# A change to a kernel

A Trainium2 kernel in raw Bass. Each change is traced through the code before it is run; then its result is given, and at the end why.

## The inputs

From the reference program:

~~~python
kernel_name = 'mk_macaron_d2_jaxref_r8_f5cf4f'
~~~

The reference program's inputs, by name, type and shape:

~~~text
L0_attn_x: float32 [16, 256, 128]
L0_attn_Wqa: float32 [128, 64]
L0_attn_Wqb: float32 [64, 128]
L0_attn_Wkva: float32 [128, 32]
L0_attn_Wkvb: float32 [32, 64]
L0_attn_Wout: float32 [128, 128]
L0_attn_bout: float32 [128]
L0_ffn_w_gate: float32 [352, 128]
L0_ffn_w_up: float32 [352, 128]
L0_ffn_w_down: float32 [128, 352]
L1_attn_Wqkv: float32 [128, 384]
L1_attn_bqkv: float32 [384]
L1_attn_Wout: float32 [128, 128]
L1_attn_bout: float32 [128]
L1_ffn_router_w: float32 [8, 128]
L1_ffn_w_gate: float32 [8, 128, 512]
L1_ffn_w_up: float32 [8, 128, 512]
L1_ffn_w_down: float32 [8, 512, 128]
~~~

## The kernel

This version passes the check below. Parts that the changes do not touch are left out, as marked.

~~~python
from contextlib import ExitStack
import numpy as np
import concourse.bass as bass
from concourse import mybir
F32 = mybir.dt.float32
BF16 = mybir.dt.bfloat16
I32 = mybir.dt.int32
ALU = mybir.AluOpType
ACT = mybir.ActivationFunctionType
AX = mybir.AxisListType
P = 128
D = 128
B, S = 16, 256
NT = B * S // P
EPS = 1e-5
I0 = 352
BLK = 16
NBX, NBH = D // BLK, I0 // BLK
HC = [(0, 128), (128, 128), (256, 96)]
EXPO, HALF = 0x7F800000, 0x00400000
BINADE, BASE = 2.0 ** 23 / 12, 2.0 ** 23 * 2 / 3
MAGIC = 1.5 * 2.0 ** 22
NUDGE = 1.0 - 2.0 ** -22
H, DH = 16, 8
SL = 64
QL, KVL = 64, 32
NEG = -1e30
NE, FF = 8, 512
FC = FF // P
GT = 4
NG = NT // GT
RING = 4
NS = 72
UN = 24
TABLES = P + 2 * P + 3 * 384
NL = NS + RING
assert NS % UN == 0 and UN % RING == 0 and NS >= (2 * NT * P + NE * (P - 1)) // P
CR = 2
ROUND = 1.5 * 2.0 ** 23
def ds(start, n):
    return slice(start, start + n) if isinstance(start, int) else bass.ds(start, n)
class Chain:
    def __init__(self, eng, sem):
        self.eng, self.sem, self.base, self.n = eng, sem, 0, 0
    def did(self, ins):
        ins.then_inc(self.sem, 1)
        self.n += 1
    def settle(self):
        self.wait_ge(self.sem, self.base + self.n)
    def wait_ge(self, sem, value):
        self.eng.wait_ge(sem, value)
    def run(self, ins):
        self.did(ins)
        self.settle()
    def enter(self, i, per_pass):
        self.start = self.base + self.n
        self.base, self.n, self.per_pass = self.start + i * per_pass, 0, per_pass
    def leave(self, passes):
        assert self.n == self.per_pass, (self.n, self.per_pass)
        self.base, self.n = self.start + passes * self.per_pass, 0
def quantise(nc, ch, src, t, cols, free=None, read=None):
    c = slice(*cols)
    b = slice(cols[0] // BLK, cols[1] // BLK)
# ... lines 64 to 66 left out
    v = nc.vector
    ch.run(v.tensor_reduce(amax, blocks, AX.X, ALU.max, apply_absolute_value=True))
    if free:
        ch.wait_ge(*free)
    ch.run(v.tensor_scalar(scale, amax, 1.0 / 6.0, 1e-12, ALU.mult, ALU.max))
    ch.run(v.reciprocal(inv, scale))
    ch.run(v.tensor_scalar(inv, inv, NUDGE * 2.0 ** 22, None, ALU.mult))
    last = v.tensor_tensor(xn.rearrange("p (n k) -> p n k", k=BLK), blocks,
                           inv.unsqueeze(2).broadcast_to([P, nb, BLK]), ALU.mult)
# ... lines 76 to 78 left out
    else:
        ch.run(last)
    ch.run(v.tensor_scalar(mg.bitcast(I32), xn.bitcast(I32), 0x7FFFFFFF, None, ALU.bitwise_and))
    ch.run(v.tensor_scalar(mg, mg, MAGIC, None, ALU.max))
    return v.scalar_tensor_tensor(xn, xn, 2.0 ** -22, mg, ALU.mult, ALU.add)
def split_bias(v, ch, k):
    ch.did(v.memset(k.bias[:, :], 0.0))
    ch.run(v.tensor_copy(k.bpart[:, :], k.bload[:, :]))
    ch.did(v.tensor_copy(k.bias[0:1, :], k.bpart[0:1, :]))
    ch.run(v.tensor_tensor(k.bload[:, :], k.bload[:, :], k.bpart[:, :], ALU.subtract))
    ch.run(v.tensor_copy(k.bpart[:, :], k.bload[:, :]))
    ch.did(v.tensor_copy(k.bias[32:33, :], k.bpart[32:33, :]))
    ch.run(v.tensor_tensor(k.bload[:, :], k.bload[:, :], k.bpart[:, :], ALU.subtract))
    return v.tensor_copy(k.bias[64:65, :], k.bload[64:65, :])
QD = 6
def dequantise(nc, out, t, cols, minus, done):
    c = slice(*cols)
    b = slice(cols[0] // BLK, cols[1] // BLK)
    nb = (cols[1] - cols[0]) // BLK
    q = t["mg"][:, c]
    nc.gpsimd.tensor_tensor(q, t["xn"][:, c], t["mg"][:, c], ALU.subtract).then_inc(minus[0], 1)
    nc.gpsimd.wait_ge(*minus)
    nc.gpsimd.tensor_tensor(out[:, c].rearrange("p (n k) -> p n k", k=BLK), q.rearrange("p (n k) -> p n k", k=BLK),
                            t["scale"][:, b].unsqueeze(2).broadcast_to([P, nb, BLK]), ALU.mult).then_inc(done, 1)
class Stats:
    def __init__(self, k):
        self.k = k
        self.var = k.sem("variances_ready")
        self.std = k.sem("square_roots_ready")
        self.ready = k.sem("statistics_ready")
# ... lines 109 to 125 left out
    def scalar(self, eng, phase):
        k = self.k
        eng.wait_ge(self.var, phase + 1)
        k.nc.scalar.activation(k.std[:, :], k.veps[:, :], ACT.Sqrt).then_inc(self.std, 1)
def bn_stats(k, tile):
    return k.nc.vector.bn_stats(k.bn[:, ds(tile, 1), :], k.X[:, ds(tile, 1), :])
def normalise(k, tile, out):
    return k.nc.vector.tensor_scalar(out, k.X[:, ds(tile, 1), :], k.mean[:, ds(tile, 1)],
                                     k.rstd[:, ds(tile, 1)], ALU.subtract, ALU.mult)
class Ffn:
    N = NT // 2
    STEPS, FIRST = N + 5, 4
    HID = 2 * D
    def __init__(self, k, run):
        self.k, self.run = k, run
        self.x0 = run * self.N
        self.q0 = run * (self.N + 2)
        self.s_xn = k.sem("ffn_xn")
        self.s_xn_read = k.sem("ffn_xn_read")
        self.s_sq = k.sem("ffn_squares")
        self.s_rounded = k.sem("ffn_rounded")
        self.s_xq = k.sem("ffn_xq")
        self.s_hq = k.sem("ffn_hq")
        self.s_xqT_ps = k.sem("ffn_xqT_ps")
        self.s_xqT = k.sem("ffn_xqT")
        self.s_gu_ps = k.sem("ffn_gu_ps")
        self.s_silu = k.sem("ffn_silu")
        self.s_h = k.sem("ffn_h")
        self.s_hqT_ps = k.sem("ffn_hqT_ps")
        self.s_hqT = k.sem("ffn_hqT")
        self.s_y_ps = k.sem("ffn_y_ps")
        self.s_added = k.sem("ffn_added")
    def has(self, i):
        return not isinstance(i, int) or 0 <= i < self.N
    def later(self, i, n=1):
        return self.run or not isinstance(i, int) or i >= n
    def walk(self, eng, fn, ch=None, per=0):
        for z in range(self.FIRST):
            fn(z, z % 2)
# ... lines 165 to 174 left out
    def vector(self, eng, ch):
        k, v = self.k, self.k.nc.vector
        x0, q0, HID = self.x0, self.q0, self.HID
        def quantised(z, p):
# ... lines 179 to 187 left out
            if h:
                eng.wait_ge(self.s_h, x0 + z - 1)
            ch.run(v.tensor_reduce(amax, blocks, AX.X, ALU.max, apply_absolute_value=True))
            if x and self.later(z, 2):
# ... lines 192 to 200 left out
        def fn(z, p):
# ... lines 202 to 211 left out
            if self.has(z - 1):
                eng.wait_ge(self.s_silu, x0 + z)
                v.tensor_tensor(k.fxh[1 - p][:, HID:k.FW].rearrange("p (a b) -> p a b", a=2), k.sg[:, :, :],
                                k.PS[:, 2:4, 0:I0], ALU.mult).then_inc(self.s_h, 1)
        self.walk(eng, fn, ch, 5)
    def add(self, eng, i):
        k, v = self.k, self.k.nc.vector
        eng.wait_ge(self.s_y_ps, self.x0 + i + 1)
        v.scalar_tensor_tensor(k.X[:, ds(2 * i, 2), :], k.PS[:, 7, 0:256].rearrange("p (a b) -> p a b", a=2),
                               0.5, k.X[:, ds(2 * i, 2), :], ALU.mult, ALU.add).then_inc(self.s_added, 1)
        eng.wait_ge(self.s_added, self.x0 + i + 1)
        for j in range(2):
            bn_stats(k, 2 * i + j)
# ... lines 225 to 227 left out
        def dequantised(c, p):
            b = slice(c.start // BLK, c.stop // BLK)
            mg = k.fmg[p][:, c]
            return g.tensor_tensor(k.xhq[:, c].rearrange("p (n k) -> p n k", k=BLK), mg.rearrange("p (n k) -> p n k", k=BLK),
                                   k.fscale[:, p, b].unsqueeze(2).broadcast_to([P, b.stop - b.start, BLK]), ALU.mult)
        def fn(z, p):
            x, h = self.has(z), self.has(z - 2)
            if x or h:
                eng.wait_ge(self.s_rounded, q0 + z + 1)
            if x:
                if self.later(z):
                    eng.wait_ge(self.s_xqT_ps, x0 + z)
                dequantised(slice(0, HID), p).then_inc(self.s_xq, 1)
            if h:
                if self.later(z - 2):
                    eng.wait_ge(self.s_hqT_ps, x0 + z - 2)
                dequantised(slice(HID, k.FW), p).then_inc(self.s_hq, 1)
        self.walk(eng, fn)
    def tensor(self, eng):
        k, t = self.k, self.k.nc.tensor
        x0, HID = self.x0, self.HID
        def fn(z, p):
# ... lines 250 to 266 left out
            if x:
                eng.wait_ge(self.s_xqT, x0 + z + 1)
                if self.later(z):
                    eng.wait_ge(self.s_h, x0 + z)
                for j in range(2):
                    for w, bank in ((0, 0), (1, 2)):
# ... lines 273 to 285 left out
    def scalar(self, eng):
        k, s = self.k, self.k.nc.scalar
        x0, q0, HID = self.x0, self.q0, self.HID
        def normalised(i, p):
            for j in range(2):
                ins = s.activation(k.fxh[p][:, j * D:(j + 1) * D], k.X[:, ds(2 * i + j, 1), :].squeeze(1), ACT.Identity,
                                   bias=k.nmr[:, ds(2 * i + j, 1)], scale=k.rstd[:, ds(2 * i + j, 1)])
            ins.then_inc(self.s_xn, 1)
        eng.wait_ge(self.k.sem("statistics_ready"), self.phase + 1)
        normalised(0, 0)
        normalised(1, 1)
        def squared(z, p):
            if self.has(z) or self.has(z - 2):
                c = slice(0 if self.has(z) else HID, k.FW if self.has(z - 2) else HID)
                eng.wait_ge(self.s_xn_read, q0 + z + 1)
                if self.has(z) and self.later(z, 2):
                    eng.wait_ge(self.s_xq, x0 + z - 1)
                if self.has(z - 4) or (self.has(z - 2) and self.run):
                    eng.wait_ge(self.s_hq, x0 + z - 3)
                s.activation(k.fmg[p][:, c], k.fxn[p][:, c], ACT.Square, scale=BINADE ** 0.5).then_inc(self.s_sq, 1)
        squared(0, 0)
        def fn(z, p):
            if self.has(z):
                eng.wait_ge(self.s_xqT_ps, x0 + z + 1)
                if self.later(z):
                    eng.wait_ge(self.s_gu_ps, x0 + z)
                s.activation(k.xqT[:, :], k.PS[:, 4, 0:256], ACT.Copy).then_inc(self.s_xqT, 1)
                if not isinstance(z, int) or z + 2 < self.N:
                    eng.wait_ge(self.s_xn_read, q0 + z + 1)
                    normalised(z + 2, p)
            squared(z + 1, 1 - p)
            if self.has(z):
                eng.wait_ge(self.s_gu_ps, x0 + z + 1)
                if self.later(z):
                    eng.wait_ge(self.s_h, x0 + z)
                s.activation(k.sg[:, :, :], k.PS[:, 0:2, 0:I0], ACT.Silu).then_inc(self.s_silu, 1)
            if self.has(z - 2):
                eng.wait_ge(self.s_hqT_ps, x0 + z - 1)
                if self.later(z - 2):
                    eng.wait_ge(self.s_y_ps, x0 + z - 2)
                s.activation(k.hqT[:, :, 0:2, :].rearrange("p a b c -> p a (b c)"), k.PS[:, 5:7, 0:256], ACT.Copy)
                s.activation(k.hqT[0:96, :, 2, :], k.PS[0:96, 5:7, 256:384], ACT.Copy).then_inc(self.s_hqT, 1)
        self.walk(eng, fn)
class Attention:
    def __init__(self, k, run, low_rank):
        self.k, self.low, self.run = k, low_rank, run
        self.b0 = run * B
        name = "attn"
        self.ORDER = self.LOW_ORDER if low_rank else self.FULL_ORDER
        self.KH = 8 if low_rank else H
        self.KP = self.KH * SL // P
        self.GV = 4 if low_rank else H
        self.W = D + (self.KH + self.GV) * DH
        self.NK0 = P if low_rank else S
        self.scale = DH ** -0.5 if low_rank else float(np.float32(1.0 / np.sqrt(D)))
        self.s_xn = k.sem(name + "_xn")
        self.s_xnT_ps = k.sem(name + "_xnT_ps")
        self.s_xnT = k.sem(name + "_xnT")
        self.s_low_ps = k.sem(name + "_low_ps")
        self.s_low = k.sem(name + "_low")
        self.s_proj_ps = k.sem(name + "_proj_ps")
        self.s_r = k.sem(name + "_r")
        self.s_v = k.sem(name + "_v")
        self.s_rope = k.sem(name + "_rope")
        self.s_split_q = k.sem(name + "_split_q")
        self.s_split_k = k.sem(name + "_split_k")
        self.s_kT = k.sem(f"attn_kT{run}")
        self.s_qT = k.sem(f"attn_qT{run}")
        self.s_go = k.sem("attn_go")
        self.s_nat_ps = k.sem(name + "_nat_ps")
        self.s_nat_read = k.sem(name + "_nat_read")
        self.s_m = k.sem(name + "_m")
        self.s_mT_ps = k.sem(name + "_mT_ps")
        self.s_mrow = k.sem(name + "_mrow")
        self.s_mput = k.sem(f"attn_mput{run}")
        self.s_s_ps = k.sem(name + "_s_ps")
        self.s_p = k.sem(name + "_p")
        self.s_pv = k.sem(name + "_pv")
        self.s_kept = k.sem(name + "_kept")
        self.s_seen = k.sem(name + "_seen")
        self.s_heads = k.sem(name + "_heads")
        self.s_back_ps = k.sem(name + "_back_ps")
        self.s_o = k.sem(name + "_o")
        self.s_oT_ps = k.sem(name + "_oT_ps")
        self.s_oT = k.sem(name + "_oT")
        self.s_y_ps = k.sem(name + "_y_ps")
        self.s_added = k.sem(name + "_added")
        self.s_pool = k.sem(name + "_pool")
        self.before, self.bank, self.cleared = None, 2, None
    LOW_ORDER = [(2, "split", 1), (5, "s", 7), (3, "nat", 2), (5, "pv", 2), (3, "nat", 3), (3, "nat", 4),
# ... lines 376 to 380 left out
    FULL_ORDER = [(5, "back"), (5, "norm"), (4, "s", 2), (3, "nat", 6), (3, "nat", 7), (4, "s", 3), (5, "oT"),
# ... lines 382 to 386 left out
    BUFFERED = ("xT", "proj", "s", "nat", "back")
    SMALL = ("low", "mT", "oT", "y")
    STEPS, FIRST, PASSES = B + 5, 7, 3
    def read(self, name, a, b):
        return {"s": (self.s_p, 8 * b + a + 1), "nat": (self.s_nat_read, 8 * b + a + 1),
                "back": (self.s_o, b + 1), "xT": (self.s_xnT, b + 1),
                "proj": (self.s_r, b + 1), "low": (self.s_low, b + 1), "mT": (self.s_mrow, b + 1),
                "oT": (self.s_oT, b + 1), "y": (self.s_added, b + 1)}[name]
    def users(self, t, names):
        for stage, name, *arg in self.ORDER:
            if name in names and (name != "low" or self.low):
                if not isinstance(t, int) or 0 <= t - stage - self.b0 < B:
                    yield name, arg[0] if arg else 0, t - stage
    def walk(self, eng, fn, ch=None, per=0):
        turn = 0
        def step(t, phase):
# ... lines 403 to 434 left out
    def later(b, n=1):
        return not isinstance(b, int) or b >= n
    def nat_cols(self):
        return [(S, P), (0, S)] if self.low else [(0, S), (S, S)]
    def s_cols(self):
        return [(P, 0, S), (0, P, P)] if self.low else [(0, 0, S), (S, 0, S)]
    def masks(self, transposed):
        k, two = self.k, lambda x: x.rearrange("p (b c) -> p b c", b=2)
        if not self.low:
            return [(lambda b: b[:, P:P + 192], k.band[:, 0:192]), (lambda b: b[:, 192:384], k.band[:, 192:384])]
        if transposed:
            return [(lambda b: two(b[:, 0:2 * P])[:, :, 0:64], two(k.causal_s[:, 0:P])),
                    (lambda b: b[:, 0:2 * P], k.causal_s[:, P:3 * P])]
        return [(lambda b: b[:, P:3 * P], k.causal_n[:, 0:2 * P]),
                (lambda b: two(b[:, P:3 * P])[:, :, 64:P], two(k.causal_n[:, 2 * P:3 * P]))]
    def masked(self, t, transposed):
        k = self.k
        for e, (cols, table) in enumerate(self.masks(transposed)):
            for u in range(2):
                rows = slice(SL * u, SL * u + SL)
                last = t.matmul(cols(k.PS[:, self.bank + u, :]), k.eye2[rows, e, :], table[rows], start=False,
                                stop=e == 1, skip_group_check=True)
        return last
    def tensor(self, eng):
        k, t = self.k, self.k.nc.tensor
        KP = self.KP
        eng.wait_ge(self.s_pool, self.run + 1)
        def fn(name, a, b, p):
            if self.before:
                eng.wait_ge(*self.before)
            if self.cleared:
                eng.wait_ge(*self.cleared)
# ... lines 467 to 471 left out
            elif name == "low" and self.low:
                eng.wait_ge(self.s_xnT, b + 1)
                t.matmul(k.PS[0:QL + KVL, 1, 0:S], k.wa[:, :], k.xnT[:, :], start=True,
                         stop=True).then_inc(self.s_low_ps, 1)
            elif name == "proj":
                if self.low:
# ... lines 478 to 558 left out
    def scalar(self, eng):
        k, s = self.k, self.k.nc.scalar
        def fn(name, a, b, p):
            if name == "xT":
                eng.wait_ge(self.s_xnT_ps, b + 1)
                if self.later(b):
                    eng.wait_ge(self.s_low_ps if self.low else self.s_proj_ps, b)
                s.activation(k.xnT[:, :], k.PS[:, self.bank, 0:S], ACT.Copy).then_inc(self.s_xnT, 1)
            elif name == "low" and self.low:
                eng.wait_ge(self.s_low_ps, b + 1)
                if self.later(b):
                    eng.wait_ge(self.s_proj_ps, b)
                s.activation(k.low[:, :], k.PS[0:QL + KVL, 1, 0:S], ACT.Copy).then_inc(self.s_low, 1)
            elif name == "proj":
                eng.wait_ge(self.s_proj_ps, b + 1)
                if self.later(b):
                    eng.wait_ge(self.s_split_q, b)
                    eng.wait_ge(self.s_split_k, b)
                    eng.wait_ge(self.s_v, b)
                s.activation(k.r0[:, :, 0:self.W], k.PS[:, self.bank:self.bank + 2, 0:self.W],
                             ACT.Copy).then_inc(self.s_r, 1)
            elif name == "mT":
                eng.wait_ge(self.s_mT_ps, b + 1)
                if self.later(b, self.b0 + 1):
                    eng.wait_ge(self.s_mput, 64 * (b - self.b0))
                s.activation(k.mrow[:, :], k.PS[0:32, 1, 0:P].bitcast(BF16), ACT.Copy).then_inc(self.s_mrow, 1)
            elif name == "s":
                eng.wait_ge(self.s_s_ps, 8 * b + a + 1)
                if a % 2 == 0 and (a >= 4 or self.later(b)):
                    eng.wait_ge(self.s_pv, 4 * b + a // 2 - 1)
                w = S + self.NK0
                s.activation(k.pt[:, a % 4, :, 0:w], k.PS[:, self.bank:self.bank + 2, 0:w], ACT.Exp,
                             scale=self.scale).then_inc(self.s_p, 1)
            elif name == "evac":
                eng.wait_ge(self.s_pv, 4 * b + 2 * a + 2)
                if a == 0 and self.later(b):
                    eng.wait_ge(self.s_back_ps, b)
                s.activation(k.heads[:, 2 * a:2 * a + 2, :], k.PS[:, 0, :].rearrange("p (g t) -> p g t", g=2),
                             ACT.Copy).then_inc(self.s_heads, 1)
            elif name == "oT":
                eng.wait_ge(self.s_oT_ps, b + 1)
                if self.later(b):
                    eng.wait_ge(self.s_y_ps, b)
                s.activation(k.oT[:, :], k.PS[:, 1, 0:S], ACT.Copy).then_inc(self.s_oT, 1)
        self.walk(eng, fn)
# ... lines 604 to 689 left out
    def gpsimd(self, eng, ch):
        k, g = self.k, self.k.nc.gpsimd
        KH, GV = self.KH, self.GV
# ... lines 693 to 696 left out
        def copy(out, x):
            return g.tensor_tensor(out, x, k.gone[:, :].unsqueeze(2).unsqueeze(3).broadcast_to(list(x.shape)), ALU.mult)
# ... lines 699 to 704 left out
        def fn(name, a, b, p):
            if name == "split" and a == 0:
# ... lines 707 to 719 left out
                g.tensor_tensor(ks[:, :, :, 1, :], dk, ks[:, :, :, 0, :], ALU.subtract).then_inc(self.s_split_k, 1)
            elif name == "stk" and a == 0:
                eng.wait_ge(self.s_r, b + 1)
                if self.later(b, 3):
                    eng.wait_ge(self.s_pv, 4 * (b - 2))
                copy(k.v[p][:, :, 0:GV, 0:DH], rv).then_inc(self.s_v, 1)
            elif name == "s" and not self.low:
                eng.wait_ge(self.s_p, 8 * b + a + 1)
                eng.sem_inc(self.s_seen, 1)
# ... lines 729 to 754 left out
class Moe:
    def __init__(self, k, name, run, last):
        self.k, self.run, self.last = k, run, last
        self.s_xn = k.sem(name + "_xn")
        self.s_xnT_ps = k.sem(name + "_xnT_ps")
        self.s_xnT = k.sem(name + "_xnT")
        self.s_lg_ps = k.sem(name + "_lg_ps")
        self.s_lg = k.sem(name + "_lg")
        self.s_e = k.sem(name + "_e")
        self.s_mask = k.sem(name + "_mask")
        self.s_rank_ps = k.sem(name + "_rank_ps")
        self.s_hot = k.sem(name + "_hot")
        self.s_list_ps = k.sem(name + "_list_ps")
        self.s_eq = k.sem(name + "_eq")
        self.s_part = k.sem(name + "_part")
        self.s_eid = k.sem(name + "_eid")
        self.s_list = k.sem(name + "_list")
        self.s_xT_ps = k.sem(name + "_xT_ps")
        self.s_xT = k.sem(name + "_xT")
        self.s_gate_ps = k.sem(name + "_gate_ps")
        self.s_silu = k.sem(name + "_silu")
        self.s_up_ps = k.sem(name + "_up_ps")
        self.s_h = k.sem(name + "_h")
        self.s_wst = k.sem(name + "_wst")
        self.s_y_ps = k.sem(name + "_y_ps")
        self.s_y = k.sem(name + "_y")
        self.s_half = k.sem(name + "_half")
        self.s_added = k.sem(name + "_added")
        self.s_stored = k.sem(name + "_stored")
        self.s_scaled = k.sem(name + "_scaled")
        self.ld0, self.st0 = run * 16 * (NS // RING + 1), run * 16 * (NS // RING)
        self.ga0 = run * 16 * (NG // RING)
        self.s_ld = [k.sem(f"moe_loaded_{i}") for i in range(RING)]
        self.s_st = [k.sem(f"moe_stored_{i}") for i in range(RING)]
        self.s_ga = [k.sem(f"moe_gathered_{i}") for i in range(RING)]
    def tensor(self, eng):
        k, t = self.k, self.k.nc.tensor
        def transposes(g):
            eng.wait_ge(self.s_xn, g + 1)
            if g >= 4:
                eng.wait_ge(self.s_xnT, g - 3)
            for j in range(GT):
                last = t.transpose(k.PS[:, g % 4, j * P:(j + 1) * P], k.xng[g][:, j, :], k.ident[:, :])
            last.then_inc(self.s_xnT_ps, 1)
        def logits(g):
            eng.wait_ge(self.s_xnT, g + 1)
            for j in range(GT):
                o = (g * GT + j) * NE
                last = t.matmul(k.PS[:, 4, o:o + NE], k.xnTg[g % 4][:, j * P:(j + 1) * P], k.rw[:, :],
                                start=True, stop=True)
            last.then_inc(self.s_lg_ps, 1)
        transposes(0)
# ... lines 807 to 811 left out
        eng.wait_ge(self.s_mask, 1)
        t.matmul(k.PS[:, 5, 0:NT * NE], k.before[:, :], k.chosen[:, :], start=True, stop=True)
        t.matmul(k.PS[:, 6, 0:NT * NE], k.onesb[:, :], k.chosen[:, :], start=True, stop=True).then_inc(self.s_rank_ps, 1)
        for g in range(NG):
            eng.wait_ge(self.s_hot, g + 1)
            eng.wait_ge(self.s_part, g + 1)
            for i in range(2 * GT):
                last = t.matmul(k.PS[:, 7, 0:2 * NL], k.hotb[:, g % 2, i, :], k.hota[:, g % 2, i, :],
                                start=g + i == 0, stop=g == NG - 1 and i == 2 * GT - 1, skip_group_check=True)
            last.then_inc(self.s_list_ps, 1)
        eng.sem_inc(self.s_y_ps, CR)
        eng.wait_ge(self.s_eid, 1)
        def expert(n):
            return t.value_load(k.eid[0:1, ds(n, 1)], min_val=0, max_val=NE - 1)
        def xT(n, r, before, back):
            eng.wait_ge(self.s_ld[r], self.ld0 + 16 * before + 16)
            if back:
                eng.wait_ge(self.s_xT, n - 1)
            t.transpose(k.PS[:, 7 * (r % 2), 0:P], k.xs[:, r, 0:D], k.ident[:, :]).then_inc(self.s_xT_ps, 1)
        def up(n, p, w):
            if w == 0:
                eng.wait_ge(self.s_xT, n + 1)
                eng.wait_ge(self.s_wst, n + 1)
                eng.wait_ge(self.s_silu, n - 1 + CR)
            else:
                eng.wait_ge(self.s_h, n - 1 + CR)
            for c in range(FC):
                last = t.matmul(k.PS[:, 1 + 2 * p + w, c * P:(c + 1) * P],
                                k.wst[:, 1 - p, w, c * P:(c + 1) * P], k.xTs[:, p, :],
                                start=True, stop=True)
            last.then_inc((self.s_gate_ps, self.s_up_ps)[w], 1)
        xT(0, 0, 0, False)
        xT(1, 1, 0, False)
        up(0, 0, 0)
        up(0, 0, 1)
        with eng.Fori(0, NS // UN) as m:
            e = expert(UN * m)
            for u in range(UN):
                i, p = UN * m + u, u % 2
                up(i + 1, 1 - p, 0)
                up(i + 1, 1 - p, 1)
                xT(i + 2, (u + 2) % RING, UN // RING * m + (u + 2) // RING, True)
                e1 = expert(i + 1) if u + 1 < UN else None
                eng.wait_ge(self.s_h, i + 1 + CR)
                eng.wait_ge(self.s_y, i + CR)
                for c in range(FC):
                    last = t.matmul(k.PS[:, 6, 0:D], k.hs[:, p, c * P:(c + 1) * P], k.wdn[:, ds(e, 1), c, :].squeeze(1),
                                    start=c == 0, stop=c == FC - 1)
                last.then_inc(self.s_y_ps, 1)
                e = e1
    def scalar(self, eng):
        k, s = self.k, self.k.nc.scalar
        for g in range(NG):
            eng.wait_ge(self.s_xnT_ps, g + 1)
            if g >= 4:
                eng.wait_ge(self.s_lg_ps, g - 3)
            s.activation(k.xnTg[g % 4], k.PS[:, g % 4, :], ACT.Copy).then_inc(self.s_xnT, 1)
        eng.wait_ge(self.s_lg, 1)
        s.activation(k.ex[:, :, :], k.lg[:, :, :], ACT.Exp).then_inc(self.s_e, 1)
        for g in range(NG):
            eng.wait_ge(self.s_eq, g + 1)
            if g >= 2:
                eng.wait_ge(self.s_list_ps, g - 1)
            for r in range(2):
                rows = slice(r * GT, r * GT + GT)
                last = s.activation(k.hota[:, g % 2, rows, NL:2 * NL], k.eqa[:, g % 2, rows, :], ACT.Copy,
                                    scale=k.lists[:, P + NL + r:P + NL + r + 1])
            last.then_inc(self.s_part, 1)
        eng.sem_inc(self.s_silu, CR)
        def weights(n, p, back):
            e = s.value_load(k.eid[0:1, ds(n, 1)], min_val=0, max_val=NE - 1)
            if back:
                eng.wait_ge(self.s_up_ps, n - 1)
            s.activation(k.wst[:, 1 - p, :, :], k.wgu[:, :, ds(e, 1), :].squeeze(2), ACT.Copy).then_inc(self.s_wst, 1)
        def xT(n, p, back):
            eng.wait_ge(self.s_xT_ps, n + 1)
            if back:
                eng.wait_ge(self.s_up_ps, n - 1)
            s.activation(k.xTs[:, p, :], k.PS[:, 7 * p, 0:P], ACT.Copy).then_inc(self.s_xT, 1)
        def silu(n, p):
            eng.wait_ge(self.s_gate_ps, n + 1)
            eng.wait_ge(self.s_h, n - 1 + CR)
            s.activation(k.sgs[:, p, :], k.PS[:, 1 + 2 * p, :], ACT.Silu).then_inc(self.s_silu, 1)
        eng.wait_ge(self.s_eid, 1)
        weights(0, 0, False)
        eng.wait_ge(self.s_list_ps, NG)
        weights(1, 1, False)
        xT(0, 0, False)
        xT(1, 1, False)
        silu(0, 0)
        with eng.Fori(0, NS // RING) as m:
            for u in range(RING):
                i, p = RING * m + u, u % 2
                silu(i + 1, 1 - p)
                weights(i + 2, p, True)
                xT(i + 2, p, True)
        for g in range(NG):
            eng.wait_ge(self.s_ga[g % RING], self.ga0 + 16 * (g // RING) + 16)
            for j in range(GT):
                for r in range(2):
                    y, t = k.yr[:, g % RING, j, r, :], g * GT + j
                    last = s.activation(y, y, ACT.Copy, scale=k.wt[:, r, t:t + 1])
            last.then_inc(self.s_scaled, 1)
    def vector(self, eng, ch):
        k, v = self.k, self.k.nc.vector
        for s, n in ((self.s_h, CR), (self.s_y, CR)):
            eng.sem_inc(s, n)
        for g in range(NG):
            for j in range(GT):
                last = normalise(k, g * GT + j, k.xng[g][:, j, :])
            last.then_inc(self.s_xn, 1)
        eng.wait_ge(self.s_lg_ps, NG)
        ends = self.route(eng, ch)
        def hot(g, u):
            if not isinstance(g, int):
                eng.wait_ge(self.s_list_ps, g - 1)
            at, n = ds(g * GT, GT), [P, 2, GT, NL]
            hotb, eqa, tiles = (x[:, u, :, :].rearrange("p (r j) c -> p r j c", r=2) for x in (k.hotb, k.eqa, k.hota))
            iota = k.iotab[:, :].unsqueeze(1).unsqueeze(1)
            tile = k.iotab[:, ds(g * GT + 2, GT)].unsqueeze(1).unsqueeze(3).broadcast_to(n)
            v.tensor_tensor(eqa, iota[:, :, :, 0:NL].broadcast_to(n), k.qab[:, :, at].unsqueeze(3).broadcast_to(n),
                            ALU.is_equal).then_inc(self.s_eq, 1)
            v.tensor_tensor(hotb, iota.broadcast_to([P, 2, GT, P]),
                            k.qb[:, :, at].unsqueeze(3).broadcast_to([P, 2, GT, P]), ALU.is_equal)
            eng.wait_ge(self.s_eq, g + 1)
            v.tensor_tensor(tiles[:, :, :, 0:NL], eqa, tile, ALU.mult).then_inc(self.s_hot, 1)
        hot(0, 0)
        hot(1, 1)
        with eng.Fori(1, NG // 2) as m:
            for u in range(2):
                hot(2 * m + u, u)
        self.experts(eng, ch, ends)
        eng.wait_ge(self.s_list_ps, NG)
        ch.run(v.tensor_copy(k.low_part[:, :], k.PS[:, 7, NL:2 * NL]))
        ch.run(v.scalar_tensor_tensor(k.row[:, :], k.PS[:, 7, 0:NL], 2.0 * P, k.low_part[:, :], ALU.mult, ALU.add))
        ch.run(v.tensor_tensor(k.dst[:, :], k.row[:, :], k.lists[:, P:P + NL], ALU.max))
        v.tensor_scalar(k.src[:, :], k.dst[:, :], 1, None, ALU.logical_shift_right).then_inc(self.s_list, 1)
        def h(n, p):
            eng.wait_ge(self.s_silu, n + 1 + CR)
            eng.wait_ge(self.s_up_ps, n + 1)
            eng.wait_ge(self.s_y_ps, n - 1 + CR)
            v.tensor_tensor(k.hs[:, p, :], k.sgs[:, p, :], k.PS[:, 2 + 2 * p, :], ALU.mult).then_inc(self.s_h, 1)
        def tiles(m):
            for u in range(RING):
                i, p = RING * m + u, u % 2
                h(i + 1, 1 - p)
                eng.wait_ge(self.s_y_ps, i + 1 + CR)
                if not isinstance(m, int) or self.run:
                    eng.wait_ge(self.s_st[u], self.st0 + 16 * m)
                v.tensor_copy(k.ys[:, u, :], k.PS[:, 6, 0:D]).then_inc(self.s_y, 1)
        h(0, 0)
        tiles(0)
        with eng.Fori(1, NS // RING) as m:
            tiles(m)
        for g in range(NG):
            eng.wait_ge(self.s_scaled, g + 1)
            tiles = k.X[:, g * GT:(g + 1) * GT, :]
            for r, sem in ((0, self.s_half), (1, self.s_added)):
                v.tensor_tensor(tiles, tiles, k.yr[:, g % RING, :, r, :], ALU.add).then_inc(sem, 1)
                eng.wait_ge(sem, g + 1)
            if not self.last:
                for j in range(GT):
                    bn_stats(k, g * GT + j)
    def route(self, eng, ch):
        k, v = self.k, self.k.nc.vector
        lg, ex, oh, kk = k.lg[:, :, :], k.ex[:, :, :], k.oh, k.key[:, :, :]
        def bc(x):
            return x.unsqueeze(2).broadcast_to([P, NT, NE])
        logits = k.PS[:, 4, 0:NT * NE].rearrange("p (t e) -> p t e", e=NE)
        ch.run(v.tensor_reduce(k.mx[:, :], logits, AX.X, ALU.max))
        v.tensor_tensor(lg, logits, bc(k.mx[:, :]), ALU.subtract).then_inc(self.s_lg, 1)
        eng.wait_ge(self.s_e, 1)
        iota = k.iota[:, :].unsqueeze(1).broadcast_to([P, NT, NE])
        src = ex
        for r in range(2):
# ... lines 987 to 997 left out
        ch.run(v.reciprocal(k.mx[:, :], k.mx[:, :]))
        ch.run(v.tensor_scalar(k.mx[:, :], k.mx[:, :], 0.5, None, ALU.mult))
        for r in range(2):
            ch.did(v.tensor_tensor(k.wt[:, r, :], k.top[:, r, :], k.mx[:, :], ALU.mult))
        eng.wait_ge(self.s_rank_ps, 1)
        a, b = k.ex, k.ex2
        tot = k.lg[:, :, :]
        ch.did(v.tensor_copy(tot, k.PS[:, 6, 0:NT * NE].rearrange("p (t e) -> p t e", e=NE)))
        ch.run(v.tensor_copy(a[:, :, :], k.PS[:, 6, 0:NT * NE].rearrange("p (t e) -> p t e", e=NE)))
        d = 1
        while d < NT:
            ch.did(v.tensor_copy(b[:, 0:d, :], a[:, 0:d, :]))
            ch.run(v.tensor_tensor(b[:, d:, :], a[:, d:, :], a[:, 0:NT - d, :], ALU.add))
            a, b, d = b, a, 2 * d
        nt, e0, e1 = k.small[:, 0, :], k.small[:, 1, :], k.small[:, 2, :]
        ch.run(v.tensor_scalar(nt, a[:, NT - 1, :], P - 1.0, 1.0 / P, ALU.add, ALU.mult))
        ch.run(v.tensor_scalar(nt, nt, -(0.5 - 1.0 / 256), ROUND, ALU.add, ALU.add))
        ch.run(v.tensor_scalar(nt, nt, ROUND, None, ALU.subtract))
        ch.run(v.tensor_copy(e0, nt))
        for d in (1, 2, 4):
            ch.did(v.tensor_copy(e1[:, 0:d], e0[:, 0:d]))
            ch.run(v.tensor_tensor(e1[:, d:], e0[:, d:], e0[:, 0:NE - d], ALU.add))
            e0, e1 = e1, e0
        ch.run(v.tensor_tensor(e1, e0, nt, ALU.subtract))
        ch.run(v.tensor_scalar(e1, e1, float(P), None, ALU.mult))
        s = a[:, :, :]
        ch.run(v.tensor_tensor(s, s, tot, ALU.subtract))
        ch.run(v.tensor_tensor(s, s, k.PS[:, 5, 0:NT * NE].rearrange("p (t e) -> p t e", e=NE), ALU.add))
        ch.run(v.tensor_tensor(s, s, e1.unsqueeze(1).broadcast_to([P, NT, NE]), ALU.add))
        for r in range(2):
            ch.run(v.tensor_tensor(kk, s, oh[:, r, :, :], ALU.mult))
            ch.run(v.tensor_reduce(k.top[:, r, :], kk, AX.X, ALU.add))
        ch.run(v.tensor_scalar(k.qa[:, :, :], k.top[:, :, :], 1.0 / P, -(0.5 - 1.0 / 256), ALU.mult, ALU.add))
        ch.run(v.tensor_scalar(k.qa[:, :, :], k.qa[:, :, :], ROUND, None, ALU.add))
        ch.did(v.tensor_scalar(k.qab[:, :, :], k.qa[:, :, :], ROUND, None, ALU.subtract))
        ch.run(v.tensor_scalar(k.qa[:, :, :], k.qa[:, :, :], ROUND, None, ALU.subtract))
        ch.run(v.scalar_tensor_tensor(k.qb[:, :, :], k.qa[:, :, :], -1.0 * P, k.top[:, :, :], ALU.mult, ALU.add))
        return e0
    def experts(self, eng, ch, e0):
        k, v = self.k, self.k.nc.vector
        ends = e0[0:1, :].unsqueeze(1).broadcast_to([1, NS + 2, NE])
        tile = k.tiles[0:1, :].unsqueeze(2).broadcast_to([1, NS + 2, NE])
        ch.run(v.tensor_tensor(k.cmp[0:1, :, :], tile, ends, ALU.is_ge))
        ch.run(v.tensor_reduce(k.eidf[0:1, :], k.cmp[0:1, :, :], AX.X, ALU.add))
        v.tensor_scalar(k.eid[0:1, :], k.eidf[0:1, :], NE - 1.0, None, ALU.min).then_inc(self.s_eid, 1)
    def gpsimd(self, eng, ch):
        k, g = self.k, self.k.nc.gpsimd
        for u in range(RING):
            if self.run:
                eng.wait_ge(self.s_ld[u], self.ld0)
        eng.wait_ge(k.sem("pad_rows_stored"), 32)
        eng.wait_ge(self.s_stored, 16 * NG)
        eng.wait_ge(self.s_list, 1)
        def gather(i):
            g.indirect_dma_start(k.xs[:, i % RING, :], None, k.rows[:, :],
                                 bass.IndirectOffsetOnAxis(ap=k.src[:, i:i + 1], axis=0)).then_inc(self.s_ld[i % RING], 16)
        for i in range(RING):
            gather(i)
        for i in range(NS):
            u = i % RING
            eng.wait_ge(self.s_xT_ps, i + 1)
            gather(i + RING)
            eng.wait_ge(self.s_y, i + 1 + CR)
            g.indirect_dma_start(k.outs, bass.IndirectOffsetOnAxis(ap=k.dst[:, i:i + 1], axis=0),
                                 k.ys[:, u, :], None).then_inc(self.s_st[u], 16)
    def sync(self, sp, out):
        k = self.k
        for g in range(NG):
            sp.wait_ge(self.s_xn, g + 1)
            sp.dma_start(k.rows[2 * P + g * GT * P:2 * P + (g + 1) * GT * P, :].rearrange("(j p) d -> p j d", p=P),
                         k.xng[g]).then_inc(self.s_stored, 16)
        for u in range(RING):
            sp.wait_ge(self.s_st[u], self.st0 + 16 * (NS // RING))
        sp.wait_ge(self.s_h, NS + 1 + CR)
        sp.wait_ge(self.s_wst, NS + 2)
        def put(g):
            if self.last:
                sp.dma_start(out[g * GT * P:(g + 1) * GT * P, :].rearrange("(t p) d -> p t d", p=P),
                             k.X[:, g * GT:(g + 1) * GT, :]).then_inc(k.sem("stored"), 16)
        for g in range(NG):
            u = g % RING
            if g >= RING:
                sp.wait_ge(self.s_added, g - RING + 1)
            o = RING * P + g * GT * P * 2
            sp.dma_start(k.yr[:, u], k.outs[o:o + GT * P * 2, :].rearrange(
                "(t p r) d -> p t (r d)", p=P, r=2)).then_inc(self.s_ga[u], 16)
            if g >= RING:
                put(g - RING)
        for g in range(NG - RING, NG):
            sp.wait_ge(self.s_added, g + 1)
            put(g)
        for u in range(RING):
            sp.wait_ge(self.s_ld[u], self.ld0 + 16 * (NS // RING) + 16)
class Core:
    def __init__(self, nc, ctx):
        self.nc, self.ctx, self.sems = nc, ctx, {}
        def sb(name, shape, dt=F32):
            return ctx.enter_context(nc.sbuf_tensor(name, shape, dt))
        self.X = sb("X", [P, NT, D])
        self.bn = sb("bn", [P, NT, 6])
        self.veps, self.mean, self.std, self.rstd, self.nt, self.nmr = (
            sb(n, [P, NT]) for n in ("veps", "mean", "std", "rstd", "nt", "nmr"))
        self.gone = sb("gone", [P, 1])
        self.ident, self.identb = sb("ident", [P, P]), sb("identb", [P, P], BF16)
        self.tables = sb("tables", [P, TABLES - P], BF16)
        self.eye2 = self.tables[:, 0:2 * P].rearrange("p (e c) -> p e c", e=2)
        self.band, self.causal_n, self.causal_s = (self.tables[:, 2 * P + 384 * i:2 * P + 384 * (i + 1)] for i in range(3))
        self.bias = sb("bias", [P, 5 * D], BF16)
# ... lines 1106 to 1149 left out
        self.xnTg = [wide[4][:, 0:GT * P], wide[4][:, GT * P:2 * GT * P],
                     self.heads_[:, 0:GT * P], self.heads_[:, GT * P:2 * GT * P]]
        self.lg, self.ex, self.ex2 = (sb(n, [P, NT, NE]) for n in ("lg", "ex", "ex2"))
        self.key, self.oh = sb("key", [P, NT, NE]), sb("oh", [P, 2, NT, NE])
        self.chosen, self.before = sb("chosen", [P, NT * NE], BF16), sb("before", [P, P], BF16)
        self.onesb = sb("onesb", [P, P], BF16)
        self.mx, self.top, self.wt = sb("mx", [P, NT]), sb("top", [P, 2, NT]), sb("wt", [P, 2, NT])
        self.iota, self.tiles = sb("iota", [P, NE]), sb("tiles", [1, NS + 2])
        self.small, self.cmp = sb("small", [P, 3, NE]), sb("cmp", [1, NS + 2, NE])
        self.eidf, self.eid = sb("eidf", [1, NS + 2]), sb("eid", [1, NS + 2], I32)
        self.lists, self.iotab = sb("lists", [P, P + NL + 2]), sb("iotab", [P, P], BF16)
        self.qa, self.qab, self.qb = sb("qa", [P, 2, NT]), sb("qab", [P, 2, NT], BF16), sb("qb", [P, 2, NT], BF16)
        self.low_part, self.row = sb("low_part", [P, NL]), sb("row", [P, NL])
        self.dst, self.src = sb("dst", [P, NL], I32), sb("src", [P, NL], I32)
        hot = self.pt[:, 0:3].rearrange("p a b c -> p (a b c)").bitcast(BF16)
        self.hotb = hot[:, 0:2 * 2 * GT * P].rearrange("p (u i c) -> p u i c", u=2, c=P)
        self.hota = hot[:, 2 * 2 * GT * P:2 * 2 * GT * (P + 2 * NL)].rearrange("p (u i c) -> p u i c", u=2, c=2 * NL)
        self.eqa = hot[:, 2 * 2 * GT * (P + 2 * NL):2 * 2 * GT * (P + 3 * NL)].rearrange("p (u i c) -> p u i c", u=2, c=NL)
        self.xs, self.ys = sb("xs", [P, RING, D]), sb("ys", [P, RING, D])
# ... lines 1169 to 1171 left out
        self.rows = nc.dram_tensor("rows", ((2 + NT) * P, D), F32, kind="Internal").ap()
        self.outs = nc.dram_tensor("outs", ((2 * NT + RING) * P, D), F32, kind="Internal").ap()
        self.PS = ctx.enter_context(nc.psum_tensor("PS", [P, 8, 512], F32))
    def sem(self, name):
        if name not in self.sems:
            self.sems[name] = self.ctx.enter_context(self.nc.semaphore(name))
        return self.sems[name]
NPH = 6
def build(nc, a, out):
    with ExitStack() as ctx:
# ... lines 1182 to 1193 left out
        ENGINES = 4
        NLOAD = 24
        def ended(eng, i):
            eng.drain().then_inc(s_phase, 1)
            eng.wait_ge(s_phase, ENGINES * (i + 1))
# ... lines 1199 to 1202 left out
            def load(dst, src):
                nonlocal n
                sp.dma_start(dst, src).then_inc(s_w if n < NW_FIRST else s_w2, 16)
                n += 1
# ... lines 1207 to 1232 left out
            load(k.tiles[:, :], a["tiles"])
# ... lines 1234 to 1297 left out
        def _(act):
            for i, ph in enumerate(kinds):
                stats.scalar(act, i)
                ph.scalar(act)
                ended(act, i)
# ... lines 1303 to 1321 left out
NW_FIRST = 6 + 1 + 2
NW_LOADS = 7 + 9 + 2 + 6 + NE
_SHAPE = (B, S, D)
def kernel(**inputs):
# ... lines 1326 to 1341 left out
    up, low = _np.triu(_np.full((P, P), NEG, f), 1), _np.tril(_np.full((P, P), NEG, f), -1)
# ... lines 1343 to 1347 left out
    arrays["iota"] = _np.tile(_np.arange(NE, dtype=f), (P, 1))
    p, c = _np.arange(P)[:, None], _np.arange(NL)[None, :]
    arrays["lists"] = _np.concatenate([_np.tile(_np.arange(P), (P, 1)), P * (c % RING) + p, 2 * p, 2 * p + 1], 1).astype(f)
    arrays["tiles"] = _np.arange(NS + 2, dtype=f).reshape(1, -1)
# ... lines 1352 to 1356 left out
    args = {n: nc.dram_tensor(f"in_{n}", x.shape, _mybir.dt.from_np(x.dtype), kind="ExternalInput").ap()
            for n, x in arrays.items()}
    out = nc.dram_tensor("out_0", (B * S, D), _mybir.dt.float32, kind="ExternalOutput").ap()
# ... lines 1360 to 1363 left out
~~~

## The check

Each version is built for the chip and then run in the instruction-level simulator with its race detector on. The run must end, and the outputs must be finite and agree with the reference within bounds. A version can fail by a data race, a semaphore race, a deadlock, NaN or inf, wrong values, a read of memory that it has not written, or a refusal by the build. The simulator fills memory that was never written with NaN and refuses most reads of bytes that still belong to an earlier tile. The race detector takes semaphore waits and drains, with what follows from them, as order. Queue order serves between TensorE's matmuls and transposes, except in the row-tile case below; on another engine it does not order a compute instruction's write after an earlier compute instruction's read, whatever the distance. It also counts as data races, when nothing orders them, two engines on one PSUM bank and 32-partition quadrant, reads included; two matmuls from different row tiles of one tiling mode into one bank and quadrant; and two Pool instructions in which different Q7 cores both read or both write the same 16 partitions, the cores being counted from each operand's start partition. A wait on an engine's compute instruction covers its earlier compute instructions. Most reads of SBUF or PSUM bytes last written under another tensor's name are refused, padding included.

## Change 1, to the kernel above

~~~diff
--- before.py
+++ after.py
@@ -30,11 +30,11 @@
 GT = 4
 NG = NT // GT
 RING = 4
-NS = 72
+NS = 71
 UN = 24
 TABLES = P + 2 * P + 3 * 384
-NL = NS + RING
-assert NS % UN == 0 and UN % RING == 0 and NS >= (2 * NT * P + NE * (P - 1)) // P
+NL = NS
+assert UN % RING == 0 and NS >= (2 * NT * P + NE * (P - 1)) // P
 CR = 2
 ROUND = 1.5 * 2.0 ** 23
 def ds(start, n):
@@ -782,7 +782,8 @@
         self.s_added = k.sem(name + "_added")
         self.s_stored = k.sem(name + "_stored")
         self.s_scaled = k.sem(name + "_scaled")
-        self.ld0, self.st0 = run * 16 * (NS // RING + 1), run * 16 * (NS // RING)
+        self.turns = [len(range(u, NS, RING)) for u in range(RING)]
+        self.t0 = [run * 16 * n for n in self.turns]
         self.ga0 = run * 16 * (NG // RING)
         self.s_ld = [k.sem(f"moe_loaded_{i}") for i in range(RING)]
         self.s_st = [k.sem(f"moe_stored_{i}") for i in range(RING)]
@@ -824,7 +825,7 @@
         def expert(n):
             return t.value_load(k.eid[0:1, ds(n, 1)], min_val=0, max_val=NE - 1)
         def xT(n, r, before, back):
-            eng.wait_ge(self.s_ld[r], self.ld0 + 16 * before + 16)
+            eng.wait_ge(self.s_ld[r], self.t0[r] + 16 * before + 16)
             if back:
                 eng.wait_ge(self.s_xT, n - 1)
             t.transpose(k.PS[:, 7 * (r % 2), 0:P], k.xs[:, r, 0:D], k.ident[:, :]).then_inc(self.s_xT_ps, 1)
@@ -844,14 +845,20 @@
         xT(1, 1, 0, False)
         up(0, 0, 0)
         up(0, 0, 1)
-        with eng.Fori(0, NS // UN) as m:
+        def has(n):
+            return not isinstance(n, int) or n < NS
+        def tiles(m):
             e = expert(UN * m)
             for u in range(UN):
                 i, p = UN * m + u, u % 2
-                up(i + 1, 1 - p, 0)
-                up(i + 1, 1 - p, 1)
-                xT(i + 2, (u + 2) % RING, UN // RING * m + (u + 2) // RING, True)
-                e1 = expert(i + 1) if u + 1 < UN else None
+                if not has(i):
+                    break
+                if has(i + 1):
+                    up(i + 1, 1 - p, 0)
+                    up(i + 1, 1 - p, 1)
+                if has(i + 2):
+                    xT(i + 2, (u + 2) % RING, UN // RING * m + (u + 2) // RING, True)
+                e1 = expert(i + 1) if u + 1 < UN and has(i + 1) else None
                 eng.wait_ge(self.s_h, i + 1 + CR)
                 eng.wait_ge(self.s_y, i + CR)
                 for c in range(FC):
@@ -859,6 +866,9 @@
                                     start=c == 0, stop=c == FC - 1)
                 last.then_inc(self.s_y_ps, 1)
                 e = e1
+        with eng.Fori(0, NS // UN) as m:
+            tiles(m)
+        tiles(NS // UN)
     def scalar(self, eng):
         k, s = self.k, self.k.nc.scalar
         for g in range(NG):
@@ -899,12 +909,20 @@
         xT(0, 0, False)
         xT(1, 1, False)
         silu(0, 0)
-        with eng.Fori(0, NS // RING) as m:
+        def has(n):
+            return not isinstance(n, int) or n < NS
+        def tiles(m):
             for u in range(RING):
                 i, p = RING * m + u, u % 2
-                silu(i + 1, 1 - p)
-                weights(i + 2, p, True)
-                xT(i + 2, p, True)
+                if has(i + 2):
+                    weights(i + 2, p, True)
+                if has(i + 1):
+                    silu(i + 1, 1 - p)
+                if has(i + 2):
+                    xT(i + 2, p, True)
+        with eng.Fori(0, NS // RING) as m:
+            tiles(m)
+        tiles(NS // RING)
         for g in range(NG):
             eng.wait_ge(self.s_ga[g % RING], self.ga0 + 16 * (g // RING) + 16)
             for j in range(GT):
@@ -951,18 +969,24 @@
             eng.wait_ge(self.s_up_ps, n + 1)
             eng.wait_ge(self.s_y_ps, n - 1 + CR)
             v.tensor_tensor(k.hs[:, p, :], k.sgs[:, p, :], k.PS[:, 2 + 2 * p, :], ALU.mult).then_inc(self.s_h, 1)
+        def has(n):
+            return not isinstance(n, int) or n < NS
         def tiles(m):
             for u in range(RING):
                 i, p = RING * m + u, u % 2
-                h(i + 1, 1 - p)
+                if not has(i):
+                    break
+                if has(i + 1):
+                    h(i + 1, 1 - p)
                 eng.wait_ge(self.s_y_ps, i + 1 + CR)
-                if not isinstance(m, int) or self.run:
-                    eng.wait_ge(self.s_st[u], self.st0 + 16 * m)
+                if not isinstance(m, int) or m or self.run:
+                    eng.wait_ge(self.s_st[u], self.t0[u] + 16 * m)
                 v.tensor_copy(k.ys[:, u, :], k.PS[:, 6, 0:D]).then_inc(self.s_y, 1)
         h(0, 0)
         tiles(0)
         with eng.Fori(1, NS // RING) as m:
             tiles(m)
+        tiles(NS // RING)
         for g in range(NG):
             eng.wait_ge(self.s_scaled, g + 1)
             tiles = k.X[:, g * GT:(g + 1) * GT, :]
@@ -1044,7 +1068,7 @@
         k, g = self.k, self.k.nc.gpsimd
         for u in range(RING):
             if self.run:
-                eng.wait_ge(self.s_ld[u], self.ld0)
+                eng.wait_ge(self.s_ld[u], self.t0[u])
         eng.wait_ge(k.sem("pad_rows_stored"), 32)
         eng.wait_ge(self.s_stored, 16 * NG)
         eng.wait_ge(self.s_list, 1)
@@ -1056,7 +1080,8 @@
         for i in range(NS):
             u = i % RING
             eng.wait_ge(self.s_xT_ps, i + 1)
-            gather(i + RING)
+            if i + RING < NS:
+                gather(i + RING)
             eng.wait_ge(self.s_y, i + 1 + CR)
             g.indirect_dma_start(k.outs, bass.IndirectOffsetOnAxis(ap=k.dst[:, i:i + 1], axis=0),
                                  k.ys[:, u, :], None).then_inc(self.s_st[u], 16)
@@ -1067,9 +1092,9 @@
             sp.dma_start(k.rows[2 * P + g * GT * P:2 * P + (g + 1) * GT * P, :].rearrange("(j p) d -> p j d", p=P),
                          k.xng[g]).then_inc(self.s_stored, 16)
         for u in range(RING):
-            sp.wait_ge(self.s_st[u], self.st0 + 16 * (NS // RING))
-        sp.wait_ge(self.s_h, NS + 1 + CR)
-        sp.wait_ge(self.s_wst, NS + 2)
+            sp.wait_ge(self.s_st[u], self.t0[u] + 16 * self.turns[u])
+        sp.wait_ge(self.s_h, NS + CR)
+        sp.wait_ge(self.s_wst, NS)
         def put(g):
             if self.last:
                 sp.dma_start(out[g * GT * P:(g + 1) * GT * P, :].rearrange("(t p) d -> p t d", p=P),
@@ -1087,7 +1112,7 @@
             sp.wait_ge(self.s_added, g + 1)
             put(g)
         for u in range(RING):
-            sp.wait_ge(self.s_ld[u], self.ld0 + 16 * (NS // RING) + 16)
+            sp.wait_ge(self.s_ld[u], self.t0[u] + 16 * self.turns[u])
 class Core:
     def __init__(self, nc, ctx):
         self.nc, self.ctx, self.sems = nc, ctx, {}
~~~

### Trace

1. The hunks in diff order:
   - Constants: `NS` 72→71, `NL` 76→71; the divisibility part of the assert is dropped.
   - `Moe.__init__`: `ld0`/`st0` become per-slot `turns` and `t0`.
   - `tensor` `xT`: the `s_ld` base is now `t0[r]`.
   - `tensor` loop: body `tiles(m)`, with `has` guards and a static tail `tiles(2)`.
   - `scalar` loop: the same, with `weights` moved before `silu` and tail `tiles(17)`.
   - `vector`: guards, `s_st` base `t0[u]`, tail `tiles(17)`.
   - `gpsimd`: base `t0[u]`; gathers past `NS` are skipped.
   - `sync`: the final thresholds on `s_st`, `s_h`, `s_wst`, `s_ld`.

2. Is 71 tiles enough? NT = 32, so (2·32·128 + 8·127)//128 = 9208//128 = 71. The sum of rounded-up expert counts is an integer no greater than 71.9, so the highest tile index is 70, and `iota[:, :, :, 0:NL]` covers 0..70. The assert holds with equality, and 24 % 4 is 0.

3. Shapes with `NL` = 71. `lists` is [P, 128+71+2]; its array is built from `np.arange(NL)` and the two columns 2p, 2p+1, so `k.lists[:, P + NL + r:...]` still finds them. The list matmul writes 142 columns of bank 7, and the reads `0:NL` and `NL:2 * NL` are exactly those. `hot` needs 16·(128+3·71) = 5456 bf16 elements against 5696 before, starting at the same place, so nothing grows.

4. Does an odd `NL` break an operand? `hota[..., NL:2 * NL]` starts 142 bytes into its row, a multiple of 2. The Trainium skill's SBUF page asks only that an operand start at a multiple of its element size; a 4-byte start matters for VectorE speed modes. The PSUM read starts at byte 284, a multiple of 4. These are reads of PSUM and fp32 matmul outputs, so the narrow-write rule is not met.

5. Slot counts. `range(u, 71, 4)` has lengths 18, 18, 18, 17. Gathers: four first, then i+4 for i ≤ 66, which is 71 in all and fits the turns. Stores: 71, fitting likewise. For run 1, `t0` is 288, 288, 288, 272, the exact totals left by run 0. Slot 3 therefore does not wait for an increment that never comes. The sync ends `t0[u] + 16 * self.turns[u]` equal those totals for both semaphores.

6. Tensor trips. Fori m = 0, 1 covers i = 0..47; the furthest look-ahead is xT(49). The tail m = 2 runs i = 48..70.
   - Middle: i = 47, u = 23, m = 1: xT(49) uses slot 25 % 4 = 1 and before = 6+6 = 12, and 49//4 = 12.
   - i = 68: up(69) and xT(70), slot 2, before = 12+5 = 17, wait 288+t0, which gather(70) supplies.
   - i = 69: up(70), no xT; `e1 = expert(70)`.
   - i = 70: neither, then the down matmul with that `e1`; i = 71 breaks.
   
   So up and xT run 71 times each, down 71 times. `tiles` assigns `e` locally and starts it with `expert(UN * m)`, so the tail does not use a register value from inside the loop. The static loads index eid 48..70, inside 73 columns. Twenty-three more value loads appear per run on TensorE; the registers' lifetime is builder behaviour not settled by the printed code.

7. Scalar trips. Fori m = 0..16 covers i = 0..67, reaching weights(69) and xT(69). The tail: i = 68 gives weights(70), silu(69), xT(70); i = 69 gives silu(70); i = 70 and 71 give nothing. There is no break, but every call is guarded. Totals: 71 weights, 71 xT, 71 silu.

8. Does the reorder overwrite weights still being read? weights(i+2, p) writes `wst[:, 1 - p]`, last read by up(i, p). It waits `s_up_ps` ≥ i+1, that is up(i, p, 1), and TensorE completes matmuls in order by the TensorE page, so the gate matmuls before it are covered. up(i+1, 1-p) reads the other half. The wait sits inside `weights` itself and does not come from the old preceding `silu`.

9. Does the reorder form a cycle? At i, weights(i+2) needs up(i, 1), which needs `s_h` ≥ i+1, i.e. h(0..i-2). Those need silu(0..i-2), all issued earlier by ScalarE. up(i, 0) needs wst i+1 and xT i+1, also issued earlier. Then silu(i+1) needs up(i+1, 0), which needs weights(i+1), not weights(i+2). First trip: weights(2) needs up(0) only. No cycle appears. `silu` keeps its own `s_h` ≥ i+CR wait, covering the read of `sgs[1-p]` by h(i-1).

10. Vector trips. tiles(0) does h(1..4) and copies 0..3, skipping `s_st` only in run 0. In Fori m = 1..16, slot u waits for m previous stores. The tail m = 17 waits for 17 stores, which i = u, ..., u+64 supply; h(69), h(70), copies 68..70, then a break. The added `or m` in the condition is what keeps this wait in the static tail. h totals 71, so `s_h` ends at 73, matching down(70)'s `i + 1 + CR` = 73. down(70) also needs `s_y` ≥ 72, met by copies 0..69 plus CR. The later rebinding of `tiles` to `k.X[...]` follows the last call.

11. Pool. `s_xT_ps` ≥ 71 at i = 70 is met by 71 transposes. gather(i+4) still follows the transpose that read the slot, and that transpose waited on the earlier full load. Two loads therefore do not share a semaphore in flight. The same holds for stores through the vector wait on `s_st`. Dump rows `P * (c % RING) + p` repeat only at c+4, ordered by that same wait.

12. Sync before `yr` loads. The allocation of `yr` is left out, so overlay with `wst`, `hs` or others is not guessed. Still, `s_h` ≥ 73 follows h(70), hence up(70) and silu(70), and through up(70) the last xT. `s_wst` ≥ 71 is the last weight copy. All stores imply all copies and down matmuls. Thus every expert-loop compute access is finished, and no later extra tile exists now. Both thresholds equal the totals, so neither hangs.

13. PSUM banks. Transposes alternate banks 0 and 7 with `s_xT` ≥ n-1 before reuse; gate/up banks use `s_silu` and `s_h` n-1+CR; bank 6 uses `s_y`. The tail keeps each wait beside its call, and the parity `u % 2` agrees with i because 24 and 4 are even. Bank 7's list is read before `s_list`, which precedes the gathers and so xT(1).

14. Forecast: no fault follows from the printed lines. The riskiest new access is the earlier write of `wst` by weights(i+2), closed by `eng.wait_ge(self.s_up_ps, n - 1)`. The residual risk is the extra static value loads and unseen uses of `NS` or `NL`. The version is expected to pass.

Verdict before the run: it passes the check (chance of passing: 88 in 100).

### Result

The version passed the check. It also gave the right result on a Trainium2 chip.

## Why change 1 passed

A near version failed with a data race:

~~~text
RaceCondition: Single-core race (core 0)
WRITE(ys) without proper synchronization with prior op READ(ys) that updates moe_stored_2 to 272, but this WRITE only waited on moe_stored_2 >= 256. The prior op is SDMA packets on SWDGE queue 0 (qPoolDynamic) engines 0,1,2,3,4,5,6,7,8,9,10,11,12,13,14,15 (#137 on engine 0).
Prior Instruction I-1466 :  PL DMACopy out=[dt.float32@outs_set:[[128, 8704], [1, 128]]] in=[dt.float32@ys_set+256:[[512, 128], [1, 128]], dt.int32@dst_set+66:[[71, 128], [1, 1]], R[Pool_last_index_1464]] queue=qPoolDynamic mode=Copy oob_is_err=True cce_op=AluOpType.bypass single_packet=False ant_dge_precooked=False  update:S[moe_stored_2]+=16
[cut]
~~~

From that version to this one:

~~~diff
--- before.py
+++ after.py
@@ -980,5 +980,5 @@
                     h(i + 1, 1 - p)
                 eng.wait_ge(self.s_y_ps, i + 1 + CR)
-                if not isinstance(m, int) or self.run:
+                if not isinstance(m, int) or m or self.run:
                     eng.wait_ge(self.s_st[u], self.t0[u] + 16 * m)
                 v.tensor_copy(k.ys[:, u, :], k.PS[:, 6, 0:D]).then_inc(self.s_y, 1)
~~~

The easiest place to break is the new static call `tiles(NS // RING)` on the vector queue. `tiles` uses `isinstance(m, int)` to recognise a call outside the loop, and in the old code the only such call was `tiles(0)`, whose slots had no earlier store in run 0. The tail passes m = 17, also an int, yet its slots each have 17 earlier stores. `if not isinstance(m, int) or m or self.run:` lets it wait for `self.t0[u] + 16 * m`, which is 272 in run 0.

The near version lacked `or m`, so in run 0 the tail copies had no `s_st` wait. Its message shows this: the store at `dst_set+66` is tile 66, slot 2 (`ys_set+256`), the 17th on `moe_stored_2`, raising it to 272. The write of `ys`, by its slot likely copy 70, had only the 256 left from m = 16. The deciding rule, from the message and the DMA page, is that reuse of a buffer that a DMA reads has to be ordered after that DMA, here by a wait for its full completion count.

The other counts also close: 18, 18, 18 and 17 turns per slot, used alike as base and as final threshold.

The trace in hindsight. The forecast was right. Step 10 decided it: it names the added `or m` as what keeps the wait in the static tail, and its 17 stores match the message's 272. Steps 5 and 11 close the uneven slot counts, and step 8 closes the moved `weights` by its own `s_up_ps` wait. Step 14 ranked that `wst` write as riskiest, while the near run failed at `ys`, which step 10 had already closed. Step 6 left the lifetime of the extra value-load registers open and step 12 left the allocation of `yr` open; the passing build, simulation and chip run settle both for this version.

To carry over. When the remainder of a ring loop is peeled into a static call, check every guard that uses "the index is an int" to mean "first trip": the tail index is an int too, and its slots still have stores in flight.
